# Reordering the activation-pair split between ScalarE and VectorE, with separate semaphores for the fp32 copy and for the pair sum

A Trainium2 kernel in raw Bass, reviewed for correctness before it was run.

## The reference

~~~python
import numpy as np
import jax
import jax.numpy as jnp
def _softmax(x, axis=-1):
    return jax.nn.softmax(x, axis=axis)
def _gelu(x):
    return jax.nn.gelu(x, approximate=True)
def _silu(x):
    return jax.nn.silu(x)
def _sigmoid(x):
    return jax.nn.sigmoid(x)
def _layernorm(x, axis=-1, eps=1e-05):
    m = jnp.mean(x, axis=axis, keepdims=True)
    v = jnp.var(x, axis=axis, keepdims=True)
    return (x - m) / jnp.sqrt(v + eps)
def _scatter_add(tgt, idx, src, axis=0):
    return tgt.at[idx].add(src)
def _segment_sum(src, seg, n):
    return jax.ops.segment_sum(src, seg, n)
kernel_name = 'mk_prb_d1_jaxref_r4_40b166'
def setup_inputs(seed: int=0):
    np.random.seed(seed)
    _w = jnp.asarray
    def _L0_attn_setup():
        import jax, jax.numpy as jnp
        import numpy as np
        import math
        FACTOR = 1
        key = jax.random.key(seed)
        x = jax.random.normal(key, (8, 128, 1024), dtype=jnp.float32)
        return {'x': x}
    _L0_attn_in = _L0_attn_setup()
    def _L0_ffn_setup():
        import jax, jax.numpy as jnp
        import numpy as np
        _TRIPLES = [(1, 2, 3), (1, 4, 5), (1, 7, 6), (2, 4, 6), (2, 5, 7), (3, 4, 7), (3, 6, 5)]
        def _oct_struct():
            S = np.zeros((8, 8, 8), np.float32)
            S[0, 0, 0] = 1.0
            for i in range(1, 8):
                S[0, i, i] = 1.0
                S[i, 0, i] = 1.0
                S[i, i, 0] = -1.0
            for a, b, c in _TRIPLES:
                for x, y, z in ((a, b, c), (b, c, a), (c, a, b)):
                    S[x, y, z] = 1.0
                    S[y, x, z] = -1.0
            return jnp.asarray(S)
        S_OCT = _oct_struct()
        N_EMBD = 1024
        HIDDEN = 2732
        def ternary_dequant(W):
            scale = jnp.mean(jnp.abs(W))
            Wq = scale * jnp.clip(jnp.round(W / scale), -1.0, 1.0)
            return W + jax.lax.stop_gradient(Wq - W)
        def oct_ternary_linear(xp, W):
            Wq = ternary_dequant(W)
            M = jnp.einsum('jik,jod->koid', S_OCT, Wq)
            return jnp.einsum('...id,koid->...ko', xp, M)
        key = jax.random.key(seed)
        k1, k2, k3, k4 = jax.random.split(key, 4)
        B, T = (2, 512)
        d8, h8 = (N_EMBD // 8, HIDDEN // 8)
        std_in = 1.0 / np.sqrt(N_EMBD)
        std_h = 1.0 / np.sqrt(HIDDEN)
        return {'x': jax.random.normal(k1, (B, T, N_EMBD), jnp.float32), 'w_gate': jax.random.normal(k2, (8, h8, d8), jnp.float32) * std_in, 'w_up': jax.random.normal(k3, (8, h8, d8), jnp.float32) * std_in, 'w_down': jax.random.normal(k4, (8, d8, h8), jnp.float32) * std_h}
    _L0_ffn_in = _L0_ffn_setup()
    _d = {'L0_attn_x': _L0_attn_in['x'], 'L0_ffn_w_gate': _L0_ffn_in['w_gate'], 'L0_ffn_w_up': _L0_ffn_in['w_up'], 'L0_ffn_w_down': _L0_ffn_in['w_down']}
    _x0 = _d['L0_attn_x']
    _d['L0_attn_x'] = jax.random.normal(jax.random.fold_in(jax.random.key(seed), 1), (1, 2048, 1024), dtype=_x0.dtype)
    del _x0
    return _d
def reference(L0_attn_x, L0_ffn_w_gate, L0_ffn_w_up, L0_ffn_w_down):
    def _L0_attn_ref(x):
        import jax, jax.numpy as jnp
        import numpy as np
        import math
        FACTOR = 1
        B, C, L = x.shape
        xh = x[:, None]
        f = jnp.fft.rfft(xh, axis=-1)
        corr = jnp.fft.irfft(f * jnp.conj(f), n=L, axis=-1)
        top_k = int(FACTOR * math.log(L))
        weights, delay = jax.lax.top_k(corr, top_k)
        tmp_corr = jax.nn.softmax(weights, axis=-1)
        init_index = jnp.arange(L)
        idx = (init_index[None, None, None, None, :] + delay[..., None]) % L
        pattern = jnp.take_along_axis(xh[:, :, :, None, :], idx, axis=-1)
        delays_agg = jnp.sum(pattern * tmp_corr[..., None], axis=-2)
        return delays_agg[:, 0]
    def _L0_ffn_ref(x, w_gate, w_up, w_down):
        import jax, jax.numpy as jnp
        import numpy as np
        _TRIPLES = [(1, 2, 3), (1, 4, 5), (1, 7, 6), (2, 4, 6), (2, 5, 7), (3, 4, 7), (3, 6, 5)]
        def _oct_struct():
            S = np.zeros((8, 8, 8), np.float32)
            S[0, 0, 0] = 1.0
            for i in range(1, 8):
                S[0, i, i] = 1.0
                S[i, 0, i] = 1.0
                S[i, i, 0] = -1.0
            for a, b, c in _TRIPLES:
                for x, y, z in ((a, b, c), (b, c, a), (c, a, b)):
                    S[x, y, z] = 1.0
                    S[y, x, z] = -1.0
            return jnp.asarray(S)
        S_OCT = _oct_struct()
        N_EMBD = 1024
        HIDDEN = 2732
        def ternary_dequant(W):
            scale = jnp.mean(jnp.abs(W))
            Wq = scale * jnp.clip(jnp.round(W / scale), -1.0, 1.0)
            return W + jax.lax.stop_gradient(Wq - W)
        def oct_ternary_linear(xp, W):
            Wq = ternary_dequant(W)
            M = jnp.einsum('jik,jod->koid', S_OCT, Wq)
            return jnp.einsum('...id,koid->...ko', xp, M)
        B, T, D = x.shape
        xp = x.reshape(B, T, 8, D // 8)
        gate = oct_ternary_linear(xp, w_gate).reshape(B, T, -1)
        up = oct_ternary_linear(xp, w_up).reshape(B, T, -1)
        h = jax.nn.silu(gate) * up
        hp = h.reshape(B, T, 8, h.shape[-1] // 8)
        out = oct_ternary_linear(hp, w_down).reshape(B, T, D)
        return out
    x = L0_attn_x
    xn = _layernorm(x, axis=-1)
    x = x + _L0_attn_ref(xn) + _L0_ffn_ref(xn, L0_ffn_w_gate, L0_ffn_w_up, L0_ffn_w_down)
    return x
_drawn_inputs = setup_inputs
def setup_inputs(seed=0):
    import zlib
    import numpy as np
    out = dict(_drawn_inputs(seed))
    spreads = {}
    factors = {}
    for name, (base, spread) in spreads.items():
        noise = np.random.default_rng([zlib.crc32(name.encode()), seed]).standard_normal(out[name].shape)
        drawn = base * np.exp(spread * noise) if base else spread * noise
        out[name] = jnp.asarray(drawn.astype(out[name].dtype))
    for name, factor in factors.items():
        out[name] = (out[name] * factor).astype(out[name].dtype)
    return out
~~~

## The kernel before

This version passed the check below.

Parts that the change does not touch are left out, as marked.

~~~python
def octonion_ffn_attention_kernel(nc, x, w_gate, w_up, w_down, dft, lag, out):
    import concourse.bass as bass
    from concourse import mybir
    from contextlib import ExitStack
    F32, F16, I32 = mybir.dt.float32, mybir.dt.float16, mybir.dt.int32
    ALU, ACT, AX = mybir.AluOpType, mybir.ActivationFunctionType, mybir.AxisListType
    P = 128
    ROWS, D = x.shape
    NJ, HB, DB = w_gate.shape
    QN = NJ // 2
    NC = 3
    CH = -(-HB // NC)
    HW = NC * CH
    HP = (NC - 1) * CH + P
    T = 512
    NT = T // P
    G = ROWS // T
    NU = NC * QN
    N_W = NJ * HB * DB
    EPS = 1e-5
    XS = 1024.0
    HS = 2.0 ** -6
    MARGIN = 150.0
    LAG_SCALE = 16.0
    NL = 256
    LAGS = lag.shape[2]
    TOP = 6
    STEPS = 35
    DELTA = (1, -1, -1, 1)
# ... lines 30 to 50 left out
    NS = len(slots)
    ctx = ExitStack()
    with ctx:
        def sb(name, shape, dt):
            return ctx.enter_context(nc.sbuf_tensor(name, shape, dt))
        def sem(name):
            return ctx.enter_context(nc.semaphore(name))
        wg = sb("wg", [P, NS, HP], F16)
        wu = sb("wu", [P, NS, HP], F16)
        wd = sb("wd", [CH, NS, NC, DB], F16)
        xop = sb("xop", [P, QN, 3, 2, T], F16)
        hop = sb("hop", [P, NC, QN, 3, 2, T], F16)
        xr = sb("xr", [P, NT, D], F32)
# ... lines 64 to 69 left out
        pw = yt[:, :, :].bitcast(F16).rearrange("p b (m t) -> p (b m) t", t=T)
        xs = sb("xs", [P, 2, T], F32)
        ss = sb("ss", [P, 2, T], F32)
        junk = zt[:, :, :, :].rearrange("p b t c -> p (b t c)")
        dft_sb = sb("dft_sb", [P, QN, T], F16)
# ... lines 75 to 92 left out
        rsd = sb("rsd", [P, NT], F32)
        mh = sb("mh", [P, NT], F32)
        dmin = sb("dmin", [P, NT], F32)
        rmin = sb("rmin", [P, NT], F32)
        un = sb("un", [P, NT], F32)
        hb = sb("hb", [P, NT], F32)
        fl = sb("fl", [P, NT], F32)
        fs = sb("fs", [P, 1], F32)
        flag = sb("flag", [P, 1], I32)
        pz = sb("pz", [P, 1], F32)
        prep = hop[:, :, :, :, :, :].rearrange("p c k o h t -> p (c k o h t)")
        stage, tern, wt = [], [], []
        for m in range(3):
            stage.append(prep[:, 6144 * m:6144 * (m + 1)].bitcast(F32))
            tern.append(prep[:, 18432 + 3072 * m:18432 + 3072 * (m + 1)])
            wt.append(prep[:, 27648 + 3072 * m:27648 + 3072 * (m + 1)])
        slow = prep.bitcast(F32)
        slow_x = slow[:, 0:D]
        slow_out = slow[:, D:2 * D]
        slow_corr = slow[:, 2 * D:3 * D]
        slow_w = slow[:, 3 * D:4 * D]
        slow_xx = slow[:, 4 * D:6 * D]
        slow_acc = slow[:, 6 * D:7 * D]
        slow_junk = slow[:, 7 * D:8 * D]
        slow_mask = slow[:, 8 * D:9 * D]
        slow_top = slow[:, 9 * D:9 * D + 8]
        slow_neg = slow[:, 9 * D + 8:9 * D + 9]
        slow_st = slow[:, 9 * D + 16:9 * D + 32]
        acc = ctx.enter_context(nc.psum_tensor("acc", [P, 2, 3, T], F32))
        side = ctx.enter_context(nc.psum_tensor("side", [P, 2, T], F32))
        first_banks = (side, acc[:, 1, 1:3, :])
        def weight_bank(n):
            if n >= NJ:
                return side[:, n % 2, :].bitcast(F16)
            return acc[:, n % 4 // 3, n % 4 % 3, :].bitcast(F16)
        def total_bank(m):
            return side[:, m % 2, 0:2]
        x_in = [sem(f"x_in{t}") for t in range(NT)]; w_in = [sem(f"w_in{m}") for m in range(3)]; tab_in = sem("tab_in"); zx_in = [sem(f"zx_in{n}") for n in range(2)]
        const_done = sem("const_done"); abs_done = [sem(f"abs_done{m}") for m in range(3)]; total_done = [sem(f"total_done{m}") for m in range(3)]
        total_read = sem("total_read"); tern_done = sem("tern_done"); wt_mm = sem("wt_mm"); wt_copied = sem("wt_copied")
        down_ready = sem("down_ready"); slots_ready = sem("slots_ready")
        sum_done = sem("sum_done"); mean_done = sem("mean_done"); var_done = sem("var_done"); v_done = sem("v_done")
        guess_done = sem("guess_done"); ln_done = sem("ln_done")
        tr_mm = sem("tr_mm"); tr_hi = sem("tr_hi"); tr_sum = sem("tr_sum"); tr_sumhi = sem("tr_sumhi"); x_ready = sem("x_ready")
        gate_mm = sem("gate_mm"); up_mm = sem("up_mm"); down_mm = sem("down_mm"); k_copied = sem("k_copied")
        acc0_read = sem("acc0_read"); acc1_read = sem("acc1_read"); silu_done = sem("silu_done"); h_done = sem("h_done")
        h_sum = sem("h_sum"); h_hi = sem("h_hi"); h_ready = sem("h_ready")
        dft_mm = sem("dft_mm"); power_done = sem("power_done"); lag_mm = sem("lag_mm"); bound_done = sem("bound_done")
        back_mm = sem("back_mm"); z_done = sem("z_done"); out_done = sem("out_done"); out_st = sem("out_st")
        chain = sem("chain"); pchain = sem("pchain"); flag_sum = sem("flag_sum"); flag_mm = sem("flag_mm"); flag_done = sem("flag_done")
        s_sem = {n: sem("slow_" + n) for n in ("x_in", "ex_in", "dve", "act", "st", "ob")}
        pool_tick = sem("pool_tick"); dve_tick = sem("dve_tick")
        kept = sem("kept")
        zeroed = sem("zeroed")
        least_done = sem("least_done")
        z_part = sem("z_part")
        s_lag = sem("slow_lag"); s_add = sem("slow_add")
        acc_read = (acc0_read, acc1_read)
        PER = NU + 2
        x_rows = x.rearrange("(n p) d -> n p d", p=P)
        out_rows = out.rearrange("(n p) d -> n p d", p=P)
        block = ctx.enter_context(nc.Block())
        def pair_slice(ap, g, k, b):
            return ap[bass.ds(T * g, T), (QN * b + k) * DB:(QN * b + k + 1) * DB].rearrange("(t p) c -> p t c", p=P)
        last_rows = HB - (NC - 1) * CH
        three = lambda a, w: a.rearrange("p (j d) -> p j d", j=NJ)[:, :, 0:w]
        parts = []
        for m in range(2):
            full, rest = slice(0, 2 * NJ * DB), slice(2 * NJ * DB, 3 * NJ * DB)
            parts.append([(stage[m][0:CH, full], tern[m][0:CH, full], wt[m][0:CH, full]),
                          (stage[m][0:last_rows, rest], tern[m][0:last_rows, rest], wt[m][0:last_rows, rest])])
        parts.append([(stage[2][:, 0:NJ * HB], three(tern[2][:, 0:NJ * HW], HB), wt[2][:, 0:NJ * HB])])
        @block.sync
        def _(sp):
            sp.wait_ge(w_in[0], 48)
            for t in range(NT):
                sp.dma_start(xr[:, t, :], x_rows[t, :, :]).then_inc(x_in[t], 16)
            sp.wait_ge(w_in[1], 48)
            sp.dma_start(stage[2][:, 0:NJ * HB].rearrange("p (j d) -> p j d", j=NJ), w_down.rearrange("j o d -> o j d")).then_inc(w_in[2], 16)
            for k in range(2):
                for b in range(2):
                    sp.dma_start(zx[:, k, b, :, :], pair_slice(x, 0, k, b)).then_inc(zx_in[k], 16)
            sp.dma_start(dft_sb[:, :, :], dft).then_inc(tab_in, 16)
            sp.dma_start(lag_sb[:, :, :], lag).then_inc(tab_in, 16)
            def group(g, more):
                if more:
                    sp.wait_ge(tr_mm, QN * g + QN)
                    for t in range(NT):
                        sp.dma_start(xr[:, t, :], x[bass.ds(T * g + T + P * t, P), :]).then_inc(x_in[t], 16)
# ... lines 182 to 196 left out
        def _(pe):
# ... lines 198 to 201 left out
            def transpose_weights(m, bankfuls=range(NJ // 2)):
                pe.wait_ge(tern_done, m + 1)
                for jj in bankfuls:
# ... lines 205 to 207 left out
                    bank = weight_bank(n)
                    for j in range(2):
                        for c in range(NC):
                            if m < 2:
                                src = tern[m][0:CH, :].rearrange("p (c j d) -> p c j d", c=NC, j=NJ)[:, c, 2 * jj + j, :]
                                dst = bank[:, HW * j + CH * c:HW * j + CH * (c + 1)]
                                last = nc.tensor.transpose(dst, src, ident16[0:CH, 0:CH])
                            else:
                                src = tern[m][:, 0:NJ * HW].rearrange("p (j d) -> p j d", j=NJ)[:, 2 * jj + j, CH * c:CH * (c + 1)]
                                dst = bank[0:CH, (NC * j + c) * DB:(NC * j + c + 1) * DB]
                                last = nc.tensor.transpose(dst, src, ident16[:, :])
                    last.then_inc(wt_mm, 1)
            def transpose_pair(q, banks):
                for b in range(2):
                    for t in range(NT):
                        i = QN * b + q
                        last = nc.tensor.transpose(banks[:, b, t * P:(t + 1) * P], xr[:, t, i * DB:(i + 1) * DB], ident[:, :])
                last.then_inc(tr_mm, 1)
            total(0)
            transpose_weights(0)
            total(1)
            transpose_weights(1)
            pe.wait_ge(ln_done, NT)
            for q in range(QN):
                if q == 0:
                    pe.wait_ge(total_read, 2)
                if q >= 2:
                    pe.wait_ge(tr_sum, q - 1)
                transpose_pair(q, first_banks[q % 2])
            pe.wait_ge(wt_copied, NJ)
            def triple(half, w, operands, k, first, last_chunk, before=lambda q: None):
                for q in range(QN):
                    before(q)
                    for a, o, slot in products[k][q]:
                        for h in range(2):
                            last = nc.tensor.matmul(acc[:, half, a, :], w(slot_of[slot]), operands(q, o, h),
                                                    start=first and q == 0 and h == 0,
                                                    stop=last_chunk and q == QN - 1 and h == 1)
                return last
            def gate_up(g, u):
                c, k = divmod(u, QN)
                def before(q):
                    if u == 0:
                        pe.wait_ge(x_ready, QN * g + q + 1)
                for half, w, done in ((0, wg, gate_mm), (1, wu, up_mm)):
                    pe.wait_ge(acc_read[half], PER * g + u + 1)
                    if u == QN:
                        pe.wait_ge(slots_ready, half + 1)
                    triple(half, lambda s, w=w: w[:, s, CH * c:CH * c + P], lambda q, o, h: xop[:, q, o, h, :],
                           k, True, True, before if half == 0 else lambda q: None).then_inc(done, 1)
                if 3 <= u < 7:
                    m = u - 3
                    if m == 0:
                        pe.wait_ge(tab_in, 32)
                        pe.wait_ge(wt_copied, 12)
                    if m < 2:
                        pe.wait_ge(out_done, QN * g + 1)
                    else:
                        pe.wait_ge(power_done, QN * g + m - 1)
                    for q in range(QN):
                        last = nc.tensor.matmul(side[:, m % 2, :], dft_sb[:, q, m * P:(m + 1) * P], xop[:, q, 2, 0, :],
                                                start=q == 0, stop=q == QN - 1)
                    last.then_inc(dft_mm, 1)
                if 7 <= u < 11:
                    t = u - 7
                    if t < 2:
                        pe.wait_ge(power_done, QN * g + QN)
                    else:
                        pe.wait_ge(bound_done, NT * g + t - 1)
                    for m in range(QN):
                        last = nc.tensor.matmul(side[:, t % 2, 0:LAGS], pw[:, m, t * P:(t + 1) * P], lag_sb[:, m, :],
                                                start=m == 0, stop=m == QN - 1)
                    last.then_inc(lag_mm, 1)
            def down(g, more):
                def back(k):
                    pe.wait_ge(acc_read[k % 2], PER * g + NU + k // 2 + 2)
                    if k == 0:
                        pe.wait_ge(bound_done, NT * g + NT)
                    elif more:
                        pe.wait_ge(tr_sum, QN * g + QN + k + 1)
                    else:
                        pe.wait_ge(out_done, QN * g + k + 1)
                    for b in range(2):
                        for t in range(NT):
                            last = nc.tensor.transpose(side[:, b, t * P:(t + 1) * P], yt[:, b, t * P:(t + 1) * P], ident[:, :])
                    last.then_inc(back_mm, 1)
                def next_pair(q):
                    if q == 0:
                        pe.wait_ge(ln_done, NT * g + 2 * NT)
                    if q == 1:
                        pe.wait_ge(tr_sum, QN * g + QN + 1)
                    else:
                        pe.wait_ge(out_done, QN * g + max(q, 1) + 1)
# ... lines 301 to 306 left out
                for k in range(QN):
                    pe.wait_ge(acc_read[k % 2], PER * g + NU + k // 2 + 1)
                    for c in range(NC):
                        if k == 0:
                            pe.wait_ge(h_ready, NU * g + QN * (c + 1) + 1)
                            if c == 0:
                                pe.wait_ge(down_ready, 1)
                        last = triple(k % 2, lambda s: wd[:, s, c, :], lambda q, o, h: hop[0:CH, c, q, o, h, :],
                                      k, c == 0, c == NC - 1)
                        if c == NC - 1:
                            last.then_inc(down_mm, 1)
                        for step, n in between.get((k, c), []):
                            step(n)
# ... lines 320 to 323 left out
                for u in range(QN, NU):
                    gate_up(g, u)
                down(g, more)
                if more:
                    for u in range(1, QN):
                        gate_up(g + 1, u)
            gate_up(0, 0)
            total(2)
            gate_up(0, 1)
            pe.wait_ge(total_read, 3)
            transpose_weights(2, (0, 1))
            gate_up(0, 2)
            transpose_weights(2, (2, 3))
            gate_up(0, 3)
            with pe.Fori(0, G - 1) as g:
                group(g, True)
            group(G - 1, False)
            pe.wait_ge(flag_sum, 1)
            nc.tensor.matmul(side[:, 0, 0:1], ones[:, :], fs[:, :], start=True, stop=True).then_inc(flag_mm, 1)
        @block.scalar
        def _(act):
            for m, w in ((0, w_gate), (1, w_up)):
                dst = stage[m].rearrange("p (c j d) -> p c j d", c=NC, j=NJ)
                for c in range(NC):
                    n = min(CH, HB - CH * c)
                    act.dma_start(dst[0:n, c, :, :], w[:, CH * c:CH * c + n, :].rearrange("j o d -> o j d")).then_inc(w_in[m], 16)
            def row_sum(n, t, first=False):
                act.wait_ge(x_in[t], 16 * (n + 1))
                if t:
                    act.wait_ge(sum_done, NT * n + t)
                elif not first:
                    act.wait_ge(var_done, NT * n)
                nc.scalar.activation(junk, xr[:, t, :], ACT.Copy, accum_out=sm[:, t:t + 1]).then_inc(sum_done, 1)
            def row_var(n, t):
                act.wait_ge(mean_done, n + 1)
                if t:
                    act.wait_ge(var_done, NT * n + t)
                else:
                    act.wait_ge(sum_done, NT * n + NT)
                nc.scalar.activation(junk, xr[:, t, :], ACT.Square, bias=nm[:, t:t + 1], accum_out=vr[:, t:t + 1]).then_inc(var_done, 1)
            def pair_heads(base, q, banks):
                act.wait_ge(tr_mm, base + q + 1)
                if q >= 2:
                    act.wait_ge(tr_sum, base + q - 1)
                nc.scalar.activation(xop[:, q, 0, 0, :], banks[:, 0, :], ACT.Copy, scale=XS)
                nc.scalar.activation(xs[:, q % 2, :], banks[:, 0, :], ACT.Copy, scale=XS)
                nc.scalar.activation(xop[:, q, 1, 0, :], banks[:, 1, :], ACT.Copy, scale=XS).then_inc(tr_hi, 1)
            def sum_head(base, q):
                act.wait_ge(tr_sum, base + q + 1)
                nc.scalar.activation(xop[:, q, 2, 0, :], ss[:, q % 2, :], ACT.Copy).then_inc(tr_sumhi, 1)
            def absolute(m):
                act.wait_ge(w_in[m], 16 * (3 if m < 2 else 1))
                for n, (src, val, _) in enumerate(parts[m]):
                    if m == 2:
                        src = three(src, HB)
                    last = nc.scalar.activation(val, src, ACT.Abs, accum_out=asum[0:src.shape[0], m, n:n + 1])
                last.then_inc(abs_done[m], 1)
            def weights_out(m, bankfuls=range(NJ // 2)):
                for jj in bankfuls:
                    n = NJ // 2 * m + jj
                    act.wait_ge(wt_mm, n + 1)
                    rows, width = (P, HW) if m < 2 else (CH, NC * DB)
                    nc.scalar.activation(wt[m][0:rows, 2 * width * jj:2 * width * (jj + 1)], weight_bank(n)[0:rows, 0:2 * width], ACT.Copy).then_inc(wt_copied, 1)
            for t in range(NT):
                row_sum(0, t, first=True)
            act.wait_ge(zeroed, 1)
            absolute(1)
            for t in range(NT):
                row_var(0, t)
            weights_out(0)
            absolute(2)
            weights_out(1)
            pair_heads(0, 0, first_banks[0])
            pair_heads(0, 1, first_banks[1])
            for q in range(2, QN):
                sum_head(0, q - 2)
                pair_heads(0, q, first_banks[q % 2])
            sum_head(0, QN - 2)
            sum_head(0, QN - 1)
            def gate_up(g, u, more):
                c, k = divmod(u, QN)
                act.wait_ge(gate_mm, NU * g + u + 1)
                act.wait_ge(acc1_read, PER * g + u + 1)
                nc.scalar.activation(kb[0:CH, :], acc[0:CH, 0, 0, :], ACT.Copy).then_inc(k_copied, 1)
                act.wait_ge(acc0_read, PER * g + u + 2)
                nc.scalar.activation(gb[:, :, :], gb[:, :, :], ACT.Silu, scale=gsc[0:CH, :]).then_inc(silu_done, 1)
                act.wait_ge(up_mm, NU * g + u + 1)
                nc.scalar.activation(kb[0:CH, :], acc[0:CH, 1, 0, :], ACT.Copy).then_inc(k_copied, 1)
                act.wait_ge(h_sum, NU * g + u + 1)
                nc.scalar.activation(hop[0:CH, c, k, :, 0, :], hh[:, :, :], ACT.Copy).then_inc(h_hi, 1)
                if 3 <= u < 7:
                    m = u - 3
                    act.wait_ge(dft_mm, QN * g + m + 1)
                    nc.scalar.activation(pw[:, m, :], side[:, m % 2, :], ACT.Square, scale=1.0 / (8.0 * XS)).then_inc(power_done, 1)
                if more and 4 <= u < 6:
                    for t in range(2 * (u - 4), 2 * (u - 4) + 2):
# ... lines 420 to 422 left out
            def down(g, more):
                def k_out(k):
                    act.wait_ge(down_mm, QN * g + k + 1)
                    act.wait_ge(acc_read[(k + 1) % 2], PER * g + NU + (k + 1) // 2 + 1)
                    nc.scalar.activation(kb[:, :], acc[:, k % 2, 0, :], ACT.Copy).then_inc(k_copied, 1)
                def split(q):
                    pair_heads(QN * g + QN, q, side)
# ... lines 430 to 467 left out
        def _(dve):
# ... lines 469 to 488 left out
                nc.vector.tensor_scalar_mul(nm[:, :], sm[:, :], -1.0 / D).then_inc(mean_done, 1)
            def tiny(ins, at):
                ins.then_inc(v_done, 1)
                dve.wait_ge(v_done, at)
            def variance(n):
                dve.wait_ge(var_done, NT * n + NT)
                nc.vector.tensor_scalar(vr[:, :], vr[:, :], 1.0 / D, EPS, ALU.mult, ALU.add).then_inc(v_done, 1)
            def rstd(n):
                dve.wait_ge(guess_done, n + 1)
                tiny(nc.vector.tensor_tensor(rr[:, :], r0[:, :], r0[:, :], ALU.mult), 5 * n + 2)
                tiny(nc.vector.tensor_tensor(rr[:, :], rr[:, :], vr[:, :], ALU.mult), 5 * n + 3)
                tiny(nc.vector.tensor_scalar(rr[:, :], rr[:, :], -0.5, 1.5, ALU.mult, ALU.add), 5 * n + 4)
                tiny(nc.vector.tensor_tensor(rs[:, :], r0[:, :], rr[:, :], ALU.mult), 5 * n + 5)
            def thresholds(m):
                dve.wait_ge(total_done[m], 1)
                nc.vector.tensor_reduce(tot[:, m:m + 1], total_bank(m), AX.X, ALU.add).then_inc(total_read, 1)
                dve.wait_ge(total_read, m + 1)
                link(nc.vector.tensor_scalar_mul(thr[:, m:m + 1], tot[:, m:m + 1], 0.5 / N_W))
                link(nc.vector.tensor_scalar_mul(nthr[:, m:m + 1], tot[:, m:m + 1], -0.5 / N_W))
            def ternary(m):
                for src, _, neg in parts[m]:
                    link(nc.vector.tensor_scalar(neg, src, nthr[0:src.shape[0], m:m + 1], None, ALU.is_lt))
                for src, val, neg in parts[m]:
                    if m == 2:
                        src, neg = three(src, HB), three(neg, HB)
                    last = nc.vector.scalar_tensor_tensor(val, src, thr[0:src.shape[0], m:m + 1], neg, ALU.is_gt, ALU.subtract)
                last.then_inc(tern_done, 1)
            def weight_slots(m, lo, hi, ready):
                dve.wait_ge(wt_copied, NJ // 2 * (m + 1))
                rows, width = (P, HW) if m < 2 else (CH, NC * DB)
                part = lambda j: wt[m][0:rows, width * j + lo:width * j + hi]
                for n, (p, ca, cb) in enumerate(slots):
                    dst = (wg[:, n, :], wu[:, n, :], wd[:, n, :, :].rearrange("p c d -> p (c d)"))[m][:, lo:hi]
                    if not (ca and cb):
                        last = nc.vector.tensor_scalar_mul(dst, part(p if ca else p + 4), float(ca + cb))
                    elif ca == cb == -1:
                        last = nc.vector.scalar_tensor_tensor(dst, part(p), -1.0, part(p + 4), ALU.mult, ALU.subtract)
                    elif ca == 1:
                        last = nc.vector.tensor_tensor(dst, part(p), part(p + 4), ALU.add if cb == 1 else ALU.subtract)
                    else:
                        last = nc.vector.tensor_tensor(dst, part(p + 4), part(p), ALU.subtract)
                last.then_inc(ready, 1)
            def split_pair(base, q, banks):
                dve.wait_ge(tr_hi, base + q + 1)
                for b in range(2):
                    nc.vector.scalar_tensor_tensor(xop[:, q, b, 1, :], banks[:, b, :], XS, xop[:, q, b, 0, :], ALU.mult, ALU.subtract)
                if q >= 2:
                    dve.wait_ge(x_ready, base + q - 1)
                nc.vector.scalar_tensor_tensor(ss[:, q % 2, :], banks[:, 1, :], XS, xs[:, q % 2, :], ALU.mult, ALU.add).then_inc(tr_sum, 1)
            dve.wait_ge(w_in[0], 48)
            for n, (src, _, _) in enumerate(parts[0]):
                last = nc.vector.tensor_reduce(asum[0:src.shape[0], 0, n:n + 1], src, AX.X, ALU.add, apply_absolute_value=True)
            last.then_inc(abs_done[0], 1)
            thresholds(0)
            ternary(0)
            mean(0)
            thresholds(1)
            ternary(1)
            variance(0)
            rstd(0)
            for t in range(NT):
                nc.vector.tensor_scalar(xr[:, t, :], xr[:, t, :], nm[:, t:t + 1], rs[:, t:t + 1], ALU.add, ALU.mult).then_inc(ln_done, 1)
            weight_slots(0, 0, P, acc0_read)
            for q in range(QN):
                split_pair(0, q, first_banks[q % 2])
            weight_slots(1, 0, P, acc1_read)
            link(nc.vector.tensor_scalar_mul(gsc[:, :], thr[:, 0:1], 2.0 / XS))
            link(nc.vector.reciprocal(hsc[:, :], thr[:, 0:1]))
            link(nc.vector.tensor_scalar_mul(hsc[:, :], hsc[:, :], 0.5 * HS / XS))
            def out_of_k(rows, half, k, dst):
                nc.vector.tensor_tensor(dst[:, 0, :], acc[0:rows, half, 1, :], kb[0:rows, :], ALU.add)
                return nc.vector.tensor_tensor(dst[:, 1, :], acc[0:rows, half, 2, :], kb[0:rows, :],
                                               ALU.add if DELTA[k] == 1 else ALU.subtract)
            def least(g):
                def then(ins, n):
                    ins.then_inc(least_done, 1)
                    dve.wait_ge(least_done, 5 * g + n)
                then(nc.vector.tensor_tensor(hb[:, :], rsd[:, :], rsd[:, :], ALU.mult), 1)
                then(nc.vector.tensor_scalar(hb[:, :], hb[:, :], -2.0 * LAG_SCALE * D * EPS, 2.0 * LAG_SCALE * D, ALU.mult, ALU.add), 2)
                dve.wait_ge(bound_done, NT * g + NT)
                then(nc.vector.tensor_tensor(hb[:, :], hb[:, :], un[:, :], ALU.subtract), 3)
                then(nc.vector.tensor_tensor(hb[:, :], hb[:, :], dmin[:, :], ALU.min), 4)
                then(nc.vector.tensor_tensor(rmin[:, :], rmin[:, :], hb[:, :], ALU.min), 5)
            def gate_up(g, u, more):
                c, k = divmod(u, QN)
                dve.wait_ge(k_copied, (2 * NU + QN) * g + 2 * u + 1)
                out_of_k(CH, 0, k, gb).then_inc(acc0_read, 1)
                dve.wait_ge(k_copied, (2 * NU + QN) * g + 2 * u + 2)
                dve.wait_ge(h_ready, NU * g + u + 1)
                out_of_k(CH, 1, k, hh).then_inc(acc1_read, 1)
                dve.wait_ge(silu_done, NU * g + u + 1)
                dve.wait_ge(acc1_read, PER * g + u + 2)
                nc.vector.scalar_tensor_tensor(hh[:, 0:2, :], gb[:, :, :], hsc[0:CH, :], hh[:, 0:2, :], ALU.mult, ALU.mult).then_inc(h_done, 1)
                if u == 6:
                    keep_stats(g)
# ... lines 584 to 596 left out
            def finish(g, k):
# ... lines 598 to 600 left out
                nc.vector.scalar_tensor_tensor(z, side[:, :, :].rearrange("p b t -> p (b t)"), osc[:, :], z,
                                               ALU.mult, ALU.add).then_inc(out_done, 1)
            def down(g, more):
                def down_y(k):
# ... lines 605 to 632 left out
            thresholds(2)
            link(nc.vector.tensor_scalar(osc[:, :], thr[:, 0:1], thr[:, 1:2], 8.0 / HS, ALU.mult, ALU.mult))
            link(nc.vector.tensor_tensor(osc[:, :], osc[:, :], thr[:, 2:3], ALU.mult))
            ternary(2)
            gate_up(0, 1, True)
# ... lines 638 to 645 left out
            link(nc.vector.tensor_scalar(fl[:, :], rmin[:, :], MARGIN * LAG_SCALE, None, ALU.is_lt))
            nc.vector.tensor_reduce(fs[:, :], fl[:, :], AX.X, ALU.add).then_inc(flag_sum, 1)
            dve.wait_ge(flag_mm, 1)
            nc.vector.tensor_copy(flag[:, :], side[:, 0, 0:1]).then_inc(flag_done, 1)
            dve.wait_ge(flag_done, 1)
            rows_left = dve.value_load(flag[0:1, 0:1])
            with dve.If(rows_left > 0):
                with dve.Fori(0, ROWS // P) as n:
# ... lines 654 to 661 left out
                    dve.wait_ge(s_sem["x_in"], 32 * n + 32)
                    then(nc.vector.tensor_reduce(col(0), slow_x, AX.X, ALU.add))
                    then(nc.vector.tensor_scalar_mul(col(1), col(0), 1.0 / D))
                    then(nc.vector.tensor_scalar(slow_acc, slow_x, col(1), None, ALU.subtract))
                    then(nc.vector.scalar_tensor_tensor(slow_junk, slow_acc, 1.0, slow_acc, ALU.mult, ALU.mult, accum_out=col(2)))
                    then(nc.vector.tensor_scalar(col(3), col(2), 1.0 / D, EPS, ALU.mult, ALU.add))
                    then(nc.vector.tensor_scalar(col(5).bitcast(I32), col(3).bitcast(I32), 1, None, ALU.arith_shift_right))
                    then(nc.vector.tensor_copy(col(6), col(5).bitcast(I32)))
                    then(nc.vector.tensor_scalar(col(6), col(6), -1.0, float(0x5F3759DF), ALU.mult, ALU.add))
                    then(nc.vector.tensor_copy(col(5).bitcast(I32), col(6)))
                    for _ in range(4):
                        then(nc.vector.tensor_tensor(col(6), col(5), col(5), ALU.mult))
                        then(nc.vector.tensor_tensor(col(6), col(6), col(3), ALU.mult))
                        then(nc.vector.tensor_scalar(col(6), col(6), -0.5, 1.5, ALU.mult, ALU.add))
                        then(nc.vector.tensor_tensor(col(5), col(5), col(6), ALU.mult))
                    then(nc.vector.tensor_scalar(xx, slow_acc, col(5), None, ALU.mult))
                    then(nc.vector.tensor_copy(slow_xx[:, D:2 * D], xx))
                    with dve.Fori(0, D) as d:
                        nc.vector.tensor_tensor(slow_junk, xx, slow_xx[:, bass.ds(d, D)], ALU.mult).then_inc(s_lag, 1)
                        dve.wait_ge(s_lag, D * 2 * n + 2 * d + 1)
                        nc.vector.tensor_reduce(slow_corr[:, bass.ds(d, 1)], slow_junk, AX.X, ALU.add).then_inc(s_lag, 1)
                        dve.wait_ge(s_lag, D * 2 * n + 2 * d + 2)
                        dve.nop()
# ... lines 685 to 690 left out
                    dve.wait_ge(s_sem["ex_in"], n + 1)
                    then(nc.vector.scalar_tensor_tensor(slow_w, slow_w, 1.0, slow_mask, ALU.mult, ALU.mult, accum_out=col(7)))
                    then(nc.vector.reciprocal(col(8), col(7)))
                    then(nc.vector.tensor_scalar(slow_w, slow_w, col(8), None, ALU.mult))
                    then(nc.vector.tensor_scalar(slow_acc, xx, -1.0, None, ALU.mult))
                    with dve.Fori(0, D) as d:
                        nc.vector.tensor_scalar(slow_junk, slow_xx[:, bass.ds(d, D)], slow_w[:, bass.ds(d, 1)], None, ALU.mult).then_inc(s_add, 1)
                        dve.wait_ge(s_add, D * 2 * n + 2 * d + 1)
                        nc.vector.tensor_tensor(slow_acc, slow_acc, slow_junk, ALU.add).then_inc(s_add, 1)
                        dve.wait_ge(s_add, D * 2 * n + 2 * d + 2)
                        dve.nop()
                    nc.vector.tensor_tensor(slow_out, slow_out, slow_acc, ALU.add).then_inc(s_sem["ob"], 1)
                    dve.nop()
            dve.nop()
        @block.gpsimd
        def _(pool):
# ... lines 707 to 710 left out
            for m in (ident, ident16):
                nc.gpsimd.affine_select(out=m[:, :], in_=m[:, :], compare_op=ALU.not_equal, fill=1.0, base=0,
                                        pattern=[[-1, P]], channel_multiplier=1).then_inc(const_done, 1)
            def guess(n):
                pool.wait_ge(v_done, 5 * n + 1)
                nc.gpsimd.tensor_tensor(r0[:, :], vr[:, :], mh[:, :], ALU.pow).then_inc(guess_done, 1)
            def normalise(n):
                pool.wait_ge(v_done, 5 * n + 5)
                pool.sem_inc(pool_tick, 1)
                for t in range(NT):
                    nc.gpsimd.tensor_scalar(xr[:, t, :], xr[:, t, :], nm[:, t:t + 1], rs[:, t:t + 1], ALU.add, ALU.mult).then_inc(ln_done, 1)
            def split_pair(base, q):
                pool.wait_ge(tr_sumhi, base + q + 1)
                nc.gpsimd.tensor_tensor(xop[:, q, 2, 1, :], ss[:, q % 2, :], xop[:, q, 2, 0, :], ALU.subtract).then_inc(x_ready, 1)
            guess(0)
            pool.sem_inc(pool_tick, 1)
# ... lines 727 to 729 left out
            def gate_up(g, u):
                c, k = divmod(u, QN)
                pool.wait_ge(h_done, NU * g + u + 1)
                nc.gpsimd.tensor_tensor(hh[:, 2, :], hh[:, 0, :], hh[:, 1, :], ALU.add).then_inc(h_sum, 1)
                pool.wait_ge(h_hi, NU * g + u + 1)
                nc.gpsimd.tensor_tensor(hop[0:CH, c, k, :, 1, :], hh[:, :, :], hop[0:CH, c, k, :, 0, :], ALU.subtract).then_inc(h_ready, 1)
            def down(g, more):
                def residual(k):
# ... lines 738 to 741 left out
                    for t in range(NT):
                        last = nc.gpsimd.tensor_scalar(zt[:, :, t, :], zx[:, k % 2, :, t, :], nmd[:, t:t + 1], rsd[:, t:t + 1], ALU.add, ALU.mult)
                    last.then_inc(z_part, 1)
                    pool.wait_ge(z_part, QN * g + k + 1)
                    flat = zx[:, k % 2, :, :, :].rearrange("p b t c -> p (b t c)")
                    nc.gpsimd.tensor_tensor(flat, flat, zt[:, :, :, :].rearrange("p b t c -> p (b t c)"), ALU.add).then_inc(z_done, 1)
                def split(q):
                    split_pair(QN * g + QN, q)
# ... lines 750 to 770 left out
def kernel(L0_attn_x, L0_ffn_w_gate, L0_ffn_w_up, L0_ffn_w_down):
# ... lines 772 to 775 left out
    L, P = 1024, 128
# ... lines 777 to 796 left out
    args = [nc.dram_tensor(n, a.shape, _mybir.dt.from_np(a.dtype), kind="ExternalInput").ap() for n, a in arrays.items()]
    out = nc.dram_tensor("out_y", (2048, L), _mybir.dt.float32, kind="ExternalOutput").ap()
# ... lines 799 to 802 left out
~~~

## The change

The split of each transposed pair into fp16 high and low parts is rearranged so that the pair sum is ready earlier. ScalarE writes the fp32 copy `xs` first and signals `xs_done`. VectorE then forms `ss` at once and signals `ss_done`, so the sum's high and low parts can proceed on ScalarE and GpSimd while VectorE makes the low parts of the two members. `tr_sum` now marks the end of all VectorE work on a pair, and TensorE waits for it beside `x_ready`.

~~~diff
--- before.py
+++ after.py
@@ -132,9 +132,9 @@
         total_read = sem("total_read"); tern_done = sem("tern_done"); wt_mm = sem("wt_mm"); wt_copied = sem("wt_copied")
         down_ready = sem("down_ready"); slots_ready = sem("slots_ready")
         sum_done = sem("sum_done"); mean_done = sem("mean_done"); var_done = sem("var_done"); v_done = sem("v_done")
         guess_done = sem("guess_done"); ln_done = sem("ln_done")
-        tr_mm = sem("tr_mm"); tr_hi = sem("tr_hi"); tr_sum = sem("tr_sum"); tr_sumhi = sem("tr_sumhi"); x_ready = sem("x_ready")
+        tr_mm = sem("tr_mm"); tr_hi = sem("tr_hi"); xs_done = sem("xs_done"); ss_done = sem("ss_done"); tr_sum = sem("tr_sum"); tr_sumhi = sem("tr_sumhi"); x_ready = sem("x_ready")
         gate_mm = sem("gate_mm"); up_mm = sem("up_mm"); down_mm = sem("down_mm"); k_copied = sem("k_copied")
         acc0_read = sem("acc0_read"); acc1_read = sem("acc1_read"); silu_done = sem("silu_done"); h_done = sem("h_done")
         h_sum = sem("h_sum"); h_hi = sem("h_hi"); h_ready = sem("h_ready")
         dft_mm = sem("dft_mm"); power_done = sem("power_done"); lag_mm = sem("lag_mm"); bound_done = sem("bound_done")
@@ -247,8 +247,9 @@
             def gate_up(g, u):
                 c, k = divmod(u, QN)
                 def before(q):
                     if u == 0:
+                        pe.wait_ge(tr_sum, QN * g + q + 1)
                         pe.wait_ge(x_ready, QN * g + q + 1)
                 for half, w, done in ((0, wg, gate_mm), (1, wu, up_mm)):
                     pe.wait_ge(acc_read[half], PER * g + u + 1)
                     if u == QN:
@@ -363,14 +364,14 @@
                 nc.scalar.activation(junk, xr[:, t, :], ACT.Square, bias=nm[:, t:t + 1], accum_out=vr[:, t:t + 1]).then_inc(var_done, 1)
             def pair_heads(base, q, banks):
                 act.wait_ge(tr_mm, base + q + 1)
                 if q >= 2:
-                    act.wait_ge(tr_sum, base + q - 1)
+                    act.wait_ge(ss_done, base + q - 1)
+                nc.scalar.activation(xs[:, q % 2, :], banks[:, 0, :], ACT.Copy, scale=XS).then_inc(xs_done, 1)
                 nc.scalar.activation(xop[:, q, 0, 0, :], banks[:, 0, :], ACT.Copy, scale=XS)
-                nc.scalar.activation(xs[:, q % 2, :], banks[:, 0, :], ACT.Copy, scale=XS)
                 nc.scalar.activation(xop[:, q, 1, 0, :], banks[:, 1, :], ACT.Copy, scale=XS).then_inc(tr_hi, 1)
             def sum_head(base, q):
-                act.wait_ge(tr_sum, base + q + 1)
+                act.wait_ge(ss_done, base + q + 1)
                 nc.scalar.activation(xop[:, q, 2, 0, :], ss[:, q % 2, :], ACT.Copy).then_inc(tr_sumhi, 1)
             def absolute(m):
                 act.wait_ge(w_in[m], 16 * (3 if m < 2 else 1))
                 for n, (src, val, _) in enumerate(parts[m]):
@@ -528,14 +529,16 @@
                     else:
                         last = nc.vector.tensor_tensor(dst, part(p + 4), part(p), ALU.subtract)
                 last.then_inc(ready, 1)
             def split_pair(base, q, banks):
+                if q >= 2:
+                    dve.wait_ge(x_ready, base + q - 1)
+                dve.wait_ge(xs_done, base + q + 1)
+                nc.vector.scalar_tensor_tensor(ss[:, q % 2, :], banks[:, 1, :], XS, xs[:, q % 2, :], ALU.mult, ALU.add).then_inc(ss_done, 1)
                 dve.wait_ge(tr_hi, base + q + 1)
                 for b in range(2):
-                    nc.vector.scalar_tensor_tensor(xop[:, q, b, 1, :], banks[:, b, :], XS, xop[:, q, b, 0, :], ALU.mult, ALU.subtract)
-                if q >= 2:
-                    dve.wait_ge(x_ready, base + q - 1)
-                nc.vector.scalar_tensor_tensor(ss[:, q % 2, :], banks[:, 1, :], XS, xs[:, q % 2, :], ALU.mult, ALU.add).then_inc(tr_sum, 1)
+                    last = nc.vector.scalar_tensor_tensor(xop[:, q, b, 1, :], banks[:, b, :], XS, xop[:, q, b, 0, :], ALU.mult, ALU.subtract)
+                last.then_inc(tr_sum, 1)
             dve.wait_ge(w_in[0], 48)
             for n, (src, _, _) in enumerate(parts[0]):
                 last = nc.vector.tensor_reduce(asum[0:src.shape[0], 0, n:n + 1], src, AX.X, ALU.add, apply_absolute_value=True)
             last.then_inc(abs_done[0], 1)
~~~

## The check

The check is the build for the chip, then a run in the instruction-level simulator with its race detector on. The run must end, and the outputs must be finite and agree with the reference within bounds. The ways it can end:

A. it passes
B. a data race: two accesses to the same memory (SBUF, PSUM or DRAM) that nothing orders, a PSUM bank conflict among them
C. a semaphore race: a wait that different increments can meet, or an increment or clear that is not ordered with a wait and can change what the wait sees
D. deadlock or hang: instructions wait on each other for ever, whether the build finds the cycle, the simulator stops, or the run times out
E. NaN or inf turns up in an output or on the way
F. wrong values: finite, but they differ from the reference by more than the check allows
G. a read of memory that was never written or still holds another tile's data, or an access out of bounds
H. the build refuses the kernel: no space, an operand or instruction that the hardware rules do not allow, or a check of the builder such as low-precision accumulation
I. the chip stops the program with an error

## The review, before the run

**PSUM banks of a pair (least trusted).** `side` is `[P, 2, T]` in fp32 with T = 512, so `banks[:, 0, :]` and `banks[:, 1, :]` are one 2 KiB bank each. The same holds for `acc[:, 1, 1:3, :]`.

Before the change, VectorE touched the banks only after `tr_hi`, which is attached to ScalarE's last read. The two engines never shared a bank.

After the change, ScalarE runs three activations:
- `xs` from bank 0, which signals `xs_done`;
- `xop[:, q, 0, 0, :]` from bank 0;
- `xop[:, q, 1, 0, :]` from bank 1, which signals `tr_hi`.

VectorE now waits only for `dve.wait_ge(xs_done, base + q + 1)`. It then issues `scalar_tensor_tensor(ss[:, q % 2, :], banks[:, 1, :], XS, ...)`. ScalarE's third activation reads the same `banks[:, 1, :]` on all four quadrants. It does not wait for `ss_done` of this pair, and VectorE has not yet waited for `tr_hi`. No path orders the two reads.

The overlap is also likely in time. By the Trainium skill's VectorE page, ScalarE's second activation costs about (172+512)/1.2 = 570 ns. VectorE's read of 512 fp32 with a PSUM operand costs about (120+512)/0.96 = 658 ns. VectorE is therefore still in bank 1 when ScalarE arrives there.

The Trainium skill's PSUM page counts ScalarE-read against VectorE-read on one bank and quadrant as a collision. The bytes are only read, so an ordinary read/write rule would stay silent; a bank rule would not. In `gate_up` and `down` the `kb` copies and `out_of_k` use different banks: `kb` comes from `acc[..., 0, :]`, while `out_of_k` reads indices 1 and 2. Nothing there shows that the detector tolerates shared reads.

**Low parts against the matmuls.** `x_ready` now follows only `ss_done` → `tr_sumhi` → GpSimd, so it no longer implies that `xop[:, q, b, 1, :]` is written. The added `pe.wait_ge(tr_sum, QN * g + q + 1)` closes this. `tr_sum` rises once per pair after the b = 1 low part, giving QN per group. Later u and the up half follow in PE order. Safe.

**Reuse of the banks by TensorE.** `transpose_pair` and `back` still wait on `tr_sum`. VectorE's last bank read now carries it, and that read comes after `tr_hi`, so both readers are finished. `total(2)` follows `gate_up(0, 0)`, which has waited for every `tr_sum`. Safe.

**`xs` slots.** For q ≥ 2, ScalarE waits `ss_done >= base + q - 1`, which is the read of pair q-2 from the same slot. For q < 2 of a later group, `tr_mm` comes after PE's waits on the previous group's pairs. Safe.

**`ss` slots.** VectorE waits `x_ready >= base + q - 1` before overwriting. GpSimd's read of pair q-2 is then done, and that read followed ScalarE's `sum_head(q-2)`. For q = 0 and 1 the chain `xs_done` ← `tr_mm` ← PE covers it. Safe.

**`xop` rewrite in a new group.** ScalarE's writes come after `tr_mm`. VectorE's come after `tr_hi`. Both follow the PE matmuls of the group before. Safe.

**Counts and deadlock.** `xs_done` and `ss_done` each rise once per pair from one engine, with the same base as `tr_hi`, so no foreign increment can meet a wait. VectorE's earlier `x_ready` wait at q = 2 needs `sum_head(0)`, which ScalarE issues before `pair_heads(0, 2, ...)` and which needs only `ss_done` 1. In the later groups, `pair_heads(q)` waits on pair q-2's `ss_done` and on `tr_mm`, neither of which depends on pair q's `ss`. The part of `down` that is not shown could add a wait, but no cycle appears in what is shown.

**Numerics, operands, space.** The expressions are unchanged, and each VectorE instruction keeps a single PSUM input. Two more semaphores are no strain on 256. No new read precedes its write.

Chances: A 21%, B 72%, C 1%, D 3%, E 0.5%, F 1%, G 0.5%, H 0.5%, I 0.5%.

Forecast: B

## The result

The version failed with a data race.

~~~text
PsumBankConflict: PSUM bank conflict (core 0): DVE READ(side) and the earlier Activation READ(side) both use PSUM bank 7, partitions 0-31, and nothing orders them: the earlier instruction is Activation instruction #28 and engine DVE is only synchronized with Activation instructions through #26. Two engines may not access one 2048-byte PSUM bank within the same 32-partition quadrant at the same time, reads included and whether or not their bytes overlap (here partitions 0-127 on Activation and 0-127 on DVE): the bank is one single-ported RAM per partition and the hardware does not arbitrate. On trn2 the NEFF runs to completion and NRT reports TRAINIUM_NC_ERROR_TYPE_PSUM_COLLISION (NRT_EXEC_COMPLETED_WITH_ERR, code 1004), a colliding read can return corrupted data and a colliding Activation or DVE write is mostly dropped; measured for every pairing of a PE write, an Activation read or write and a DVE read or write in one block, clean across quadrants and across banks. Order the two with a semaphore wait, or put them on different banks. (neuron-cc's scheduler fences such pairs, in a pass concourse does not run; Tile serializes the accesses to each PSUM bank.)
Prior Instruction I-2498 : ACT Activation out=[dt.float16@xop_set+1024:[[12288, 128], [1, 512]]] in=[dt.float32@side_set+512:[[1024, 128], [1, 512]], 0, 1024, 0] func=ActivationFunctionType.Copy  update:S[tr_hi]++1
Current Instruction I-3059 : DVE TensorScalarPtr wait:S[xs_done]>=1 out=[dt.float32@ss_set:[[1024, 128], [1, 512]]] in=[dt.float32@side_set+512:[[1024, 128], [1, 512]], 1024, dt.float32@xs_set:[[1024, 128], [1, 512]]] op0=AluOpType.mult reverse0=False op1=AluOpType.add reverse1=False apply_transpose=False is_tensor_scalar_addr=False is_scalar_tensor_tensor=True is_tensor_tensor_scan=False negate_second_output=False  update:S[ss_done]++1
~~~

## The repair

A later version passed the same check. Against the failing version:

~~~diff
--- before.py
+++ after.py
@@ -360,21 +360,21 @@
                 if t:
                     act.wait_ge(var_done, NT * n + t)
                 else:
                     act.wait_ge(sum_done, NT * n + NT)
                 nc.scalar.activation(junk, xr[:, t, :], ACT.Square, bias=nm[:, t:t + 1], accum_out=vr[:, t:t + 1]).then_inc(var_done, 1)
             def pair_heads(base, q, banks):
                 act.wait_ge(tr_mm, base + q + 1)
                 if q >= 2:
                     act.wait_ge(ss_done, base + q - 1)
+                nc.scalar.activation(xop[:, q, 1, 0, :], banks[:, 1, :], ACT.Copy, scale=XS)
                 nc.scalar.activation(xs[:, q % 2, :], banks[:, 0, :], ACT.Copy, scale=XS).then_inc(xs_done, 1)
-                nc.scalar.activation(xop[:, q, 0, 0, :], banks[:, 0, :], ACT.Copy, scale=XS)
-                nc.scalar.activation(xop[:, q, 1, 0, :], banks[:, 1, :], ACT.Copy, scale=XS).then_inc(tr_hi, 1)
+                nc.scalar.activation(xop[:, q, 0, 0, :], banks[:, 0, :], ACT.Copy, scale=XS).then_inc(tr_hi, 1)
             def sum_head(base, q):
                 act.wait_ge(ss_done, base + q + 1)
                 nc.scalar.activation(xop[:, q, 2, 0, :], ss[:, q % 2, :], ACT.Copy).then_inc(tr_sumhi, 1)
             def absolute(m):
                 act.wait_ge(w_in[m], 16 * (3 if m < 2 else 1))
                 for n, (src, val, _) in enumerate(parts[m]):
                     if m == 2:
                         src = three(src, HB)
                     last = nc.scalar.activation(val, src, ACT.Abs, accum_out=asum[0:src.shape[0], m, n:n + 1])
@@ -528,20 +528,21 @@
                         last = nc.vector.tensor_tensor(dst, part(p), part(p + 4), ALU.add if cb == 1 else ALU.subtract)
                     else:
                         last = nc.vector.tensor_tensor(dst, part(p + 4), part(p), ALU.subtract)
                 last.then_inc(ready, 1)
             def split_pair(base, q, banks):
                 if q >= 2:
                     dve.wait_ge(x_ready, base + q - 1)
                 dve.wait_ge(xs_done, base + q + 1)
                 nc.vector.scalar_tensor_tensor(ss[:, q % 2, :], banks[:, 1, :], XS, xs[:, q % 2, :], ALU.mult, ALU.add).then_inc(ss_done, 1)
-                dve.wait_ge(tr_hi, base + q + 1)
-                for b in range(2):
+                for b in (1, 0):
+                    if b == 0:
+                        dve.wait_ge(tr_hi, base + q + 1)
                     last = nc.vector.scalar_tensor_tensor(xop[:, q, b, 1, :], banks[:, b, :], XS, xop[:, q, b, 0, :], ALU.mult, ALU.subtract)
                 last.then_inc(tr_sum, 1)
             dve.wait_ge(w_in[0], 48)
             for n, (src, _, _) in enumerate(parts[0]):
                 last = nc.vector.tensor_reduce(asum[0:src.shape[0], 0, n:n + 1], src, AX.X, ALU.add, apply_absolute_value=True)
             last.then_inc(abs_done[0], 1)
             thresholds(0)
             ternary(0)
             mean(0)
~~~

## Which parts matter

Each of these was run through the same check:

- only the part of the repair at lines 369 to 371 (from `nc.scalar.activation(xs[:, q % 2, :], banks[:, 0, :], ACT.Copy, scale=`) of the failing version: passed the check
- only the part of the repair at lines 537 to 538 (from `dve.wait_ge(tr_hi, base + q + 1)`) of the failing version: failed with a data race, as before

## Why

**The fault.** `pair_heads` issues three ScalarE activations per pair, in this order:
1. `xs` from `banks[:, 0, :]`, carrying `.then_inc(xs_done, 1)`;
2. `xop[:, q, 0, 0, :]` from `banks[:, 0, :]`;
3. `xop[:, q, 1, 0, :]` from `banks[:, 1, :]`, carrying `.then_inc(tr_hi, 1)`.

`split_pair` waits `dve.wait_ge(xs_done, base + q + 1)` and at once reads `banks[:, 1, :]` to form `ss`. The wait covers the first activation only. The third reads the same bank, and VectorE waits for `tr_hi` only after issuing `ss`. ScalarE does not wait for this pair's `ss_done` either. So the two bank-1 reads have no order in either direction.

`xs_done` is enough for the data that `ss` needs, since `ss` takes `xs` from ScalarE. It is not enough for the bank that `ss` reads. Before the change the same instruction stood behind `tr_hi`, which came after ScalarE's last read of both banks.

**How the message arises.** The VectorE instruction waits `S[xs_done]>=1`. That is `base + q + 1` with base 0 and q 0, so it is the first pair, whose banks are `side`. `acc` is 2 × 3 × 512 fp32 per partition, six banks of 2 KiB. `side` has the other two, so `side_set+512` is bank 7.

ScalarE's code before this pair holds 6 DMA starts, 4 row sums, 2 absolute sums, 4 row variances, 4 weight copies, 1 absolute sum and 4 more weight copies, 25 in all. If the tool counts these from one, #26 is the `xs` copy, #27 the first head and #28 the second head. This agrees with `update:S[tr_hi]++1` on the reported instruction and with "only synchronized with Activation instructions through #26".

**The repair.** In `pair_heads`, the bank-1 activation now comes first, then `xs` with `xs_done`, then the bank-0 head with `tr_hi`. ScalarE is in order, so `xs_done` now also implies that the bank-1 read is over. Of this pair's ScalarE reads, VectorE's `ss` read can then meet only the remaining bank-0 read, which is another bank. With `split_pair` left as it was, both low parts still follow `tr_hi`. This part alone passed the check. It is a cure: the reads get a real order and the early `ss` is kept.

The change in `split_pair`, `for b in (1, 0):` with the `tr_hi` wait moved to b = 0, does not remove the fault. Alone it failed with a data race as before, because `ss` still reads bank 1 behind the old `xs_done`. Its use is overlap: the b = 1 low part can run while ScalarE reads bank 0. That is not sound with the failing ScalarE order; in the new one `xop[:, q, 1, 0, :]` is also written before `xs_done`.

**Not settled.** The report names the first pair only. Other trips of `split_pair` with the same two lines have the same gap by reading, but no report names them. Putting the `tr_hi` wait back before `ss` would also order the reads, at the cost of the early sum (not run). No run shows whether the final order is faster.

## On a chip

Yes, harm is likely: the Trainium skill's PSUM page measured overlapping ScalarE and VectorE reads of one bank and quadrant raising `PSUM_COLLISION` with status 1004, with colliding readers mostly getting wrong data. The tool message names the same status and says that a colliding read can return corrupted data. Whether these two reads overlap in time on a chip was not run; nothing in the code keeps them apart, and the cycle formulas used in the review make overlap probable for a pair at which VectorE is already waiting for `xs_done`. For the reported first pair VectorE has `weight_slots(0, 0, P, acc0_read)` to run before it gets there, so overlap at that pair is less sure.

## The review in hindsight

The review was right on both the letter and the pair of instructions. The deciding step was to take the new wait and ask which ScalarE instruction it covers: "VectorE now waits only for `dve.wait_ge(xs_done, base + q + 1)`", while the third activation "reads the same `banks[:, 1, :]` on all four quadrants". It then checked the opposite direction, that ScalarE does not wait for this pair's `ss_done`, so no order was left.

It did not dismiss the case because both accesses are reads. It noted that an ordinary read/write rule "would stay silent; a bank rule would not", and supported the bank rule from the PSUM page and from the separate banks that the `kb` copies and `out_of_k` use. The tool reported exactly that rule.

Its other findings, such as the added `pe.wait_ge(tr_sum, QN * g + q + 1)` and the `xs` and `ss` slots, raised no report in the part run that passed, where those lines stand unchanged. Its timing estimate assumes that VectorE is already waiting at `xs_done`, which `weight_slots(0, 0, P, acc0_read)` makes doubtful for the first pair; the forecast did not need it. No other flaw shows.

## What to carry to other kernels

When a wait is moved earlier by giving a first result its own semaphore, list everything the old wait covered, not only the operand that the consumer needs. For PSUM, that list includes reads by other engines: a ScalarE read and a VectorE read of one bank and quadrant must be ordered even though neither writes. If the early signal is wanted, issue every access that the producer makes to the consumer's bank for this item no later than the instruction that carries the signal, and check that the producer's later accesses to that bank, those of following trips included, wait for the consumer.
